# A change to a kernel

A Trainium2 kernel in raw Bass. Each change is traced through the code before it is run; then its result is given, and at the end why.

## The inputs

From the reference program:

~~~python
kernel_name = 'mk_vit_tower_d2_tok_img256_r4_e4b103'
~~~

The reference program's inputs, by name, type and shape:

~~~text
x: float32 [4, 3, 224, 224]
L0_tok_ln1_g: float32 [192]
L0_tok_ln1_b: float32 [192]
L0_tok_W1: float32 [192, 64]
L0_tok_b1: float32 [64]
L0_tok_ln2_g: float32 [64]
L0_tok_ln2_b: float32 [64]
L0_tok_Wp1: float32 [64, 64]
L0_tok_bp1: float32 [64]
L0_tok_lnp_g: float32 [64]
L0_tok_lnp_b: float32 [64]
L0_tok_Wp2: float32 [64, 64]
L0_tok_bp2: float32 [64]
L0_attn_wq: float32 [64, 64]
L0_attn_wk: float32 [64, 64]
L0_attn_wv: float32 [64, 64]
L0_attn_wa: float32 [64, 128]
L0_attn_wg: float32 [64, 64]
L0_attn_wo: float32 [64, 64]
L0_attn_gn_weight: float32 [64]
L0_attn_gn_bias: float32 [64]
L0_attn_bias: float32 [64]
L0_ffn_sW1: float32 [64, 64]
L0_ffn_sb1: float32 [64]
L0_ffn_sW2: float32 [64, 128]
L0_ffn_sb2: float32 [128]
L0_ffn_sW3: float32 [128, 64]
L0_ffn_sb3: float32 [64]
L0_ffn_eW1: float32 [4, 64, 128]
L0_ffn_eb1: float32 [4, 128]
L0_ffn_eW2: float32 [4, 128, 64]
L0_ffn_eb2: float32 [4, 64]
L0_ffn_eW3: float32 [4, 64, 64]
L0_ffn_eb3: float32 [4, 64]
L0_ffn_gW: float32 [64, 4]
L0_ffn_gb: float32 [4]
L1_attn_Q: float32 [8, 32, 64]
L1_attn_K: float32 [8, 32, 64]
L1_attn_VO: float32 [8, 64, 64]
L1_ffn_router_w: float32 [8, 64]
L1_ffn_w1: float32 [8, 64, 64]
L1_ffn_b1: float32 [8, 64]
L1_ffn_w2: float32 [8, 64, 64]
L1_ffn_b2: float32 [8, 64]
~~~

## The kernel

This version passes the check below. Parts that the changes do not touch are left out, as marked.

~~~python
from contextlib import ExitStack
import numpy as np
import concourse.bass as bass
from concourse import mybir
from concourse.alu_op_type import AluOpType as ALU
F32 = mybir.dt.float32
F32R = mybir.dt.float32r
ACT = mybir.ActivationFunctionType
AX = mybir.AxisListType
B, C, IMG, PS = 4, 3, 224, 8
NP = IMG // PS
TOK = NP * NP
HALF = TOK // 2
HCOL = NP // 2
D = 64
FEAT = C * PS * PS
KF = FEAT // 2
REP = 3
EPS = 1e-5
T = 112
NT = TOK // T
HEADS, R = 8, 32
HG = 4
NH = B * HEADS
LEAD = 12
E0, E1 = 4, 8
GT = 98
NGT = HALF // GT
HROWS = 98
GROUPS = 7
class Tally:
    def __init__(self, start=0):
        self.n, self.reg = start, 0
    def one(self):
        self.n += 1
        return 1
    def now(self):
        return self.reg + self.n
    def next(self):
        return self.reg + self.n + 1
def repeat(engine, start, stop, per, body):
    before = {t: t.n for t in per}
    with engine.Fori(start, stop) as i:
        for t, k in per.items():
            t.reg = (i - start) * k if start else i * k
        body(i)
        for t, k in per.items():
            assert t.n - before[t] == k, (t.n - before[t], k)
    for t, k in per.items():
        t.n, t.reg = before[t] + k * (stop - start), 0
TABLE_A = [("ident", 128), ("center", 128), ("mean", 128), ("w1", 2 * D), ("wp1", 128), ("wp2", 128),
# ... lines 52 to 58 left out
TABLE_B = [("ident", 128), ("center", 128), ("mean", 128), ("router", 2 * E1), ("mw1", E1 * 128),
           ("mw2", E1 * 128), ("mb2", 128), ("sel1", E1 * 128), ("idx1", E1), ("mb1", E1)]
def columns(table):
    at, out = 0, {}
    for name, n in table:
        out[name] = (at, at + n)
        at += n
    return out, at
COLS_A, WIDTH_A = columns(TABLE_A)
COLS_B, WIDTH_B = columns(TABLE_B)
def build(nc, x, table_a, table_b, out):
    ctx = ExitStack()
    with ctx:
        def sem(name):
            return ctx.enter_context(nc.semaphore(name))
        def sb(stack, name, shape, dt=F32):
            return stack.enter_context(nc.sbuf_tensor(name, shape, dt))
        wb = sb(ctx, "wb", [128, WIDTH_B])
        H = sb(ctx, "H", [128, B, HALF])
        xhat = sb(ctx, "xhat", [128, B, HALF])
        eps = sb(ctx, "eps", [128, 1])
        VB = sb(ctx, "VB", [128, HEADS, 2 * D + 2])
        XV = sb(ctx, "XV", [T, B, NT, D])
        reg1 = ExitStack()
        X = sb(reg1, "X", [T, C, PS, IMG])
# ... lines 84 to 102 left out
        QKH = sb(reg1, "QKH", [128, 2, B * 2, TOK], F32R)
        QKL = sb(reg1, "QKL", [128, 2, B * 2, TOK], F32R)
        reg2 = ExitStack()
# ... lines 106 to 108 left out
        XF = sb(reg2, "XF", [D, B, TOK])
        reg2.close()
        reg2 = ExitStack()
        Qs = sb(reg2, "Qs", [HROWS, 4, TOK], F32R)
        Ks = sb(reg2, "Ks", [HROWS, 4, TOK], F32R)
        XVs = sb(reg2, "XVs", [T, 4, NT * D])
        VBs = sb(reg2, "VBs", [128, 4, 2 * D + 2])
        PT = sb(reg2, "PT", [T, 2, TOK])
        CT = sb(reg2, "CT", [128, 4 * T])
        mx = sb(reg2, "mx", [T, NT])
        mhl = sb(reg2, "mhl", [T, 2 * NT], F32R)
        mT = sb(reg2, "mT", [2 * NT, T], F32R)
        zi = sb(reg2, "zi", [T, NT])
        part = sb(reg2, "part", [T, NT * D])
        OUT = sb(reg2, "OUT", [T, 2 * B, NT * D])
        reg2.close()
        reg1.close()
        reg1 = ExitStack()
        g1 = sb(reg1, "g1", [128, 2, E1, HALF])
        wT1 = sb(reg1, "wT1", [96, 2, HALF], F32R)
        sel1r = sb(reg1, "sel1r", [96, E1, 128], F32R)
        gate1 = Gate(lambda n, shape, dt=F32: sb(reg1, n, shape, dt), E1)
        sqm = sb(reg1, "sqm", [128, B, HALF])
        rsm = sb(reg1, "rsm", [128, B, HALF])
        OT = sb(reg1, "OT", [T, 2, 4, 128])
        reg1.close()
        row_store = [nc.dram_tensor(f"row_store{n}", (2, TOK), F32, kind="Internal").ap() for n in range(4)]
        P = ctx.enter_context(nc.psum_tensor("P", [128, 8, 512], F32))
        def bank(n, w=HALF):
            return P[:, n, 0:w]
        def A(name, rows=128):
            lo, hi = COLS_A[name]
            return wa[0:rows, lo:hi]
        def Bt(name, rows=128):
            lo, hi = COLS_B[name]
            return wb[0:rows, lo:hi]
        def col(name, n=0, rows=128):
            lo = COLS_A[name][0] + n
            return wa[0:rows, lo:lo + 1]
        def square_buf(S):
            return sqm if S == 5 else sq
        def rstd_buf(S):
            return rsm if S == 5 else rs
# ... lines 152 to 154 left out
        vec_step, act_step = sem("vec_step"), sem("act_step")
# ... lines 156 to 163 left out
        logits_full, expo_in, expo_out, gates_ready = (sem("logits_full"), sem("expo_in"), sem("expo_out"),
                                                       sem("gates_ready"))
        hid_full, hid_done = sem("hid_full"), sem("hid_done")
        wbc_full, wbc_done, moe_full = sem("wbc_full"), sem("wbc_done"), sem("moe_full")
        qk_full, qk_hi, qk_lo = sem("qk_full"), sem("qk_hi"), sem("qk_lo")
        xv_full, xv_done, slots_set = sem("xv_full"), sem("xv_done"), sem("slots_set")
        slot_in = [sem(f"slot_in{s}") for s in range(4)]
        mrow_in = [sem(f"mrow_in{s}") for s in range(4)]
        rows_out = sem("rows_out")
        max_full, max_done, mhl_ready = sem("max_full"), sem("max_done"), sem("mhl_ready")
        st_full, exp_done, av_done, ctx_done = sem("st_full"), sem("exp_done"), sem("av_done"), sem("ctx_done")
        proj_full, proj_done = sem("proj_full"), sem("proj_done")
        sums, join_full = sem("sums"), sem("join_full")
        out_full, out_copied, stored = sem("out_full"), sem("out_copied"), [sem(f"stored{b}") for b in range(B)]
        block = ctx.enter_context(nc.Block())
        H_AFTER = {GATE: 0, MOE0: B, ATT: 2 * B, MOE1: 3 * B}
        def hid_index():
            index, n = {}, 0
            for b in range(B + 1):
                if b >= 1:
# ... lines 184 to 210 left out
        def _(sync):
            for b in range(B):
                sync.dma_start(X[NP * b:NP * (b + 1), :, :, :].rearrange("i c p w -> i c (p w)"),
                               x[b].rearrange("c (i p) w -> i c (p w)", p=PS)).then_inc(pixels_in, 16)
            sync.dma_start(wb[:, :], table_b).then_inc(wb_in, 16)
            for b in range(B):
                sync.wait_ge(normed, 4 * ATT + b + 1)
                for h in range(2):
                    sync.dma_start(XF[:, b, h * HALF:(h + 1) * HALF],
                                   xhat[h * D:(h + 1) * D, b, :]).then_inc(xf_in[b], 16)
            sync.wait_ge(slots_set, 1)
            def fill(i, b, group, s):
                rows = slice(s * R, (s + 1) * R)
                for dst, src in ((Qs[0:R, s, :], QKH[rows, 0, i, :]), (Qs[R:2 * R, s, :], QKH[rows, 0, i, :]),
                                 (Qs[2 * R:3 * R, s, :], QKL[rows, 0, i, :]),
                                 (Ks[0:R, s, :], QKH[rows, 1, i, :]), (Ks[R:2 * R, s, :], QKL[rows, 1, i, :]),
                                 (Ks[2 * R:3 * R, s, :], QKH[rows, 1, i, :])):
                    sync.dma_start(dst.bitcast(F32), src.bitcast(F32)).then_inc(slot_in[s], 16)
                sync.dma_start(XVs[:, s, :], XV[:, b, :, :].rearrange("p t d -> p (t d)")).then_inc(slot_in[s], 16)
                sync.dma_start(VBs[:, s, :], VB[:, group * 4 + s, :]).then_inc(slot_in[s], 16)
            def max_rows(i, s):
                sync.wait_ge(max_done, 8 * (4 * i + s) + 8)
                n = 4 * i + s
                sync.dma_start(row_store[s].rearrange("r (t c) -> (r t) c", c=T), mT[:, :].bitcast(F32)).then_inc(rows_out, 16)
                sync.wait_ge(rows_out, 16 * n + 16)
                sync.dma_start(Qs[96:98, s, :].bitcast(F32), row_store[s]).then_inc(mrow_in[s], 16)
            for s in range(4):
                fill(0, 0, 0, s)
            max_rows(0, 0)
            def heads(i, b, group):
                for s in range(4):
                    max_rows(i + (s == 3), (s + 1) % 4)
                    sync.wait_ge(proj_full, 4 * i + s + 1)
                    fill(i + 1, b, group, s)
            def image(b):
                heads(2 * b, b, 1)
                heads(2 * b + 1, b + 1, 0)
            repeat(sync, 0, B - 1, {}, image)
            heads(2 * B - 2, B - 1, 1)
            for s in range(1, 4):
                max_rows(2 * B - 1, s)
            rows = out.rearrange("b (k i j) d -> b k i j d", k=REP, i=NP)
            for b in range(B):
                sync.wait_ge(out_copied, 2 * (b + 1))
                for k in range(REP):
                    for h in range(2):
                        for jj in range(4):
                            nct = 4 if jj < 2 else 3
                            dst = rows[b, k, :, :, :][:, h * HCOL + jj:h * HCOL + min(jj + 4 * (nct - 1) + 1, HCOL):4, :]
                            sync.dma_start(dst, OT[jj * NP:(jj + 1) * NP, b % 2, 0:nct, h * D:(h + 1) * D]).then_inc(stored[b], 16)
            for b in range(B):
                sync.wait_ge(stored[b], 16 * REP * 8)
        @block.scalar
        def _(scalar):
            scalar.dma_start(wa[:, :], table_a).then_inc(wa_in, 16)
            steps = Tally()
            def deviations(g, p):
                scalar.wait_ge(stats_ready, g + 1)
                nc.scalar.activation(sd[:, p, :], mv[:, p, :, 1], ACT.Sqrt, bias=eps[0:T, :]).then_inc(sd_ready, 1)
            def turned_patches(g, p):
                scalar.wait_ge(turned, g + 1)
                for k in range(2):
                    nc.scalar.activation(xT[:, p, k, :], P[0:KF, 2 * p + k, 0:4 * T], ACT.Identity,
                                         bias=col("ln1_b", k, KF), scale=col("ln1_g", k, KF)).then_inc(xT_ready, 1)
            def tokens_out(g, p):
                scalar.wait_ge(patch_full, g + 1)
                nc.scalar.activation(
                    state.rearrange("p b (j i) -> p b j i", i=NP)[:, :, bass.ds(2 * g, 2), :].rearrange("p b j i -> p j b i"),
                    P[:, 4 + p, 0:2 * T].rearrange("p (j b i) -> p j b i", j=2, b=B), ACT.Identity,
                    bias=col("b1")).then_inc(t0_done, 1)
# ... lines 281 to 285 left out
            def cycle(g, p):
                deviations(g + 1, 1 - p)
                turned_patches(g, p)
                tokens_out(g - 1, 1 - p)
            def two(i):
                cycle(2 * i + 1, 1)
                cycle(2 * i + 2, 0)
# ... lines 293 to 297 left out
            def norm(S):
                for b in range(B):
                    scalar.wait_ge(centred, 4 * S + b + 1)
                    nc.scalar.activation(square_buf(S)[:, b, :], bank(b), ACT.Square).then_inc(squared, 1)
                for b in range(B):
                    scalar.wait_ge(var_full, 4 * S + b + 1)
                    nc.scalar.activation(rstd_buf(S)[:, b, :], bank(4 + b), ACT.Ln, bias=eps[:, :]).then_inc(act_step, steps.one())
                for b in range(B):
                    scalar.wait_ge(act_step, steps.now() - (B - 1 - b))
                    nc.scalar.activation(rstd_buf(S)[:, b, :], rstd_buf(S)[:, b, :], ACT.Exp, scale=-0.5).then_inc(rstd_ready, 1)
            norm(TOK2)
            for b in range(B):
                scalar.wait_ge(main_full, b + 1)
                nc.scalar.activation(state[:, b, :], bank(b), ACT.Identity, bias=col("bp1")).then_inc(t1_ready, 1)
            norm(POOL3)
            for b in range(B):
# ... lines 314 to 316 left out
            for b in range(B):
                scalar.wait_ge(main_full, B + b + 1)
                nc.scalar.activation(H[:, b, :], bank(b), ACT.Identity, bias=col("bp2")).then_inc(h0_ready, 1)
            norm(GATE)
            for b in range(B):
                scalar.wait_ge(main_full, 2 * B + b + 1)
                nc.scalar.activation(act[:, b, :], bank(b), ACT.Silu).then_inc(silu_ready, 1)
            norm(MOE0)
            def exponents(gate, n):
                src, dst = (gate.dif, gate.ex) if n == 0 else (gate.d21, gate.e21)
                nc.scalar.activation(dst, src, ACT.Exp).then_inc(expo_out, 1)
            def hidden(key, dst, func, bias=None, rows=128, width=HALF):
                k = HID[key]
                scalar.wait_ge(hid_full, k + 1)
                nc.scalar.activation(dst, P[0:rows, k % 4, 0:width], func, **({} if bias is None else dict(bias=bias)))\
                  .then_inc(hid_done, 1)
# ... lines 333 to 354 left out
            for b in range(B):
# ... lines 356 to 361 left out
                nc.scalar.activation(XV[:, b, :, 0:D - 1], P[0:T, 4 + b, 0:NT * D].rearrange("p (t d) -> p t d", d=D)[:, :, 0:D - 1],
                                     ACT.Copy).then_inc(xv_done, 1)
            scalar.wait_ge(slots_set, 1)
            def exp_tile(k, p, first):
                scalar.wait_ge(st_full, k + 1)
                if not first:
                    scalar.wait_ge(av_done, k - 1)
                nc.scalar.activation(PT[:, p, :].rearrange("p (c n) -> p c n", c=2), P[0:T, 2 + 2 * p:4 + 2 * p, 0:HALF],
                                     ACT.Exp, scale=float(D) ** -0.5).then_inc(exp_done, 1)
            def context_out(n, first):
                scalar.wait_ge(av_done, 7 * n + 7)
                if not first:
                    scalar.wait_ge(proj_full, n)
                nc.scalar.activation(CT[:, 0:3 * T], P[:, 6, 0:3 * T], ACT.Copy).then_inc(ctx_done, 1)
                nc.scalar.activation(CT[0:D, 3 * T:4 * T], P[0:D, 6, 3 * T:4 * T], ACT.Copy).then_inc(ctx_done, 1)
            def four_heads(i, first=False):
                for s in range(4):
                    for u in range(NT):
                        n, step = 4 * i + s, 7 * s + u
                        exp_tile(7 * n + u, step % 2, first and step < 2)
                        if u == 0 and not (first and s == 0):
                            context_out(n - 1, first and s == 1)
            four_heads(0, True)
            repeat(scalar, 1, 8, {}, four_heads)
            context_out(NH - 1, False)
            norm(MOE1)
            scalar.wait_ge(expo_in, 3)
            exponents(gate1, 0)
            for b in range(B + 1):
                if b >= 1:
                    hidden(("wT1", b - 1), wT1[:, (b - 1) % 2, :], ACT.Copy, rows=96)
                if b < B:
                    if b >= 2:
                        scalar.wait_ge(moe_full, B + b - 1)
                    for e in range(E1):
                        hidden(("g1", b, e), g1[:, b % 2, e, :], ACT.Gelu, Bt("mb1")[:, e:e + 1])
            for b in range(B):
                scalar.wait_ge(out_full, b + 1)
                if b >= 2:
                    scalar.wait_ge(stored[b - 2], 16 * REP * 8)
                nc.scalar.activation(OT[:, b % 2, 0:3, :], P[0:T, 4 + b % 2, 0:3 * 128].rearrange("p (c n) -> p c n", c=3),
                                     ACT.Copy).then_inc(out_copied, 1)
                nc.scalar.activation(OT[0:56, b % 2, 3, :], P[0:56, 4 + b % 2, 3 * 128:4 * 128], ACT.Copy).then_inc(out_copied, 1)
        @block.tensor
        def _(pe):
            def mm(dst, lhsT, rhs, start=True, stop=True, **more):
                return nc.tensor.matmul(dst, lhsT, rhs, start=start, stop=stop, **more)
            pe.wait_ge(wa_in, 16)
            for h in range(2):
                last = mm(P[h * D:(h + 1) * D, 7, 0:HEADS * D], A("fold", D), A("vo", D))
            last.then_inc(vo_full, 1)
            def turn(g, p):
                pe.wait_ge(xn_ready, g + 1)
                for q in range(4):
                    for k in range(2):
                        last = nc.tensor.transpose(P[0:KF, 2 * p + k, q * T:(q + 1) * T], xn[:, p, q, k * KF:(k + 1) * KF],
                                                   A("ident", T)[:, 0:T])
                last.then_inc(turned, 1)
            def project(g, p):
                pe.wait_ge(xT_ready, 2 * g + 2)
                w1 = A("w1", KF).rearrange("p (k d) -> p k d", k=2)
                for k in range(2):
                    for h in range(2):
                        last = mm(P[h * D:(h + 1) * D, 4 + p, 0:2 * T], w1[:, k, :], xT[:, p, k, 2 * T * h:2 * T * (h + 1)],
                                  k == 0, k == 1)
                last.then_inc(patch_full, 1)
            turn(0, 0)
            def two(i):
                turn(2 * i + 1, 1)
                project(2 * i, 0)
                turn(2 * i + 2, 0)
                project(2 * i + 1, 1)
            repeat(pe, 0, 3, {}, two)
            project(6, 0)
            def norm(S, src, source, count):
                for b in range(B):
                    pe.wait_ge(source, count(b))
                    mm(bank(b), Bt("center"), src[:, b, :]).then_inc(centred, 1)
                for b in range(B):
                    pe.wait_ge(squared, 4 * S + b + 1)
                    mm(bank(4 + b), Bt("mean"), square_buf(S)[:, b, :]).then_inc(var_full, 1)
            pe.wait_ge(wb_in, 16)
            pe.wait_ge(vb_ready, 1)
            norm(TOK2, state, t0_done, lambda b: GROUPS)
            for b in range(B):
                pe.wait_ge(normed, 4 * TOK2 + b + 1)
                mm(bank(b), A("wp1"), xhat[:, b, :]).then_inc(main_full, 1)
            norm(POOL3, state, t1_ready, lambda b: b + 1)
            for b in range(B):
                pe.wait_ge(silu_ready, b + 1)
                mm(bank(b), A("wp2"), act[:, b, :]).then_inc(main_full, 1)
            norm(GATE, H, h0_ready, lambda b: b + 1)
            for b in range(B):
                pe.wait_ge(normed, 4 * GATE + b + 1)
                mm(bank(b), A("wg"), xhat[:, b, :]).then_inc(main_full, 1)
            pe.wait_ge(woy_ready, 1)
            for b in range(B):
                pe.wait_ge(silu_ready, B + b + 1)
                mm(bank(4 + b), woy[:, :], act[:, b, :]).then_inc(main_full, 1)
            norm(MOE0, H, h_ready, lambda b: b + 1)
            def logits(weights, E, S):
                pe.wait_ge(normed, 4 * S + B)
                for b in range(B):
                    for ct in range(NGT):
                        at = (b * NGT + ct) * 2 * E
                        last = mm(P[0:GT, 4, at:at + 2 * E], xhat[:, b, ct * GT:(ct + 1) * GT], weights)
                last.then_inc(logits_full, 1)
            def bank_of(key, first):
                k = HID[key]
                if k - 4 >= first:
                    pe.wait_ge(hid_done, k - 3)
                return k % 4
            def gate_rows(key, wsp, b, first):
                n = bank_of(key, first)
                for ct in range(NGT):
                    last = nc.tensor.transpose(P[0:96, n, ct * GT:(ct + 1) * GT], wsp[:, b * NGT + ct, :].bitcast(F32),
                                               Bt("ident", GT)[:, 0:GT])
                last.then_inc(hid_full, 1)
# ... lines 480 to 483 left out
            def first_layer(b):
                for e in range(E0):
                    for h in range(2):
                        mm(bank(bank_of(("l1", b, e, h), 0)), ew1[:, e, h, :], xhat[:, b, :]).then_inc(hid_full, 1)
                mm(bank(bank_of(("s1", b), 0)), A("sw1"), xhat[:, b, :]).then_inc(hid_full, 1)
            def broadcast_gate(sel, rows, n):
                if n >= 2:
                    pe.wait_ge(wbc_done, n - 1)
                mm(bank(5 + n % 2), sel, rows).then_inc(wbc_full, 1)
            logits(A("gw"), E0, MOE0)
            first_layer(0)
            for b in range(B):
# ... lines 496 to 502 left out
                for h in range(2):
                    mm(bank(bank_of(("s2", b, h), 0)), sw2[:, h, :], s1[:, :]).then_inc(hid_full, 1)
                if b == 0:
                    pe.wait_ge(gates_ready, 1)
# ... lines 507 to 527 left out
            for b in range(B):
                pe.wait_ge(normed, 4 * ATT + b + 1)
                for k in range(8):
                    if 8 * b + k >= 4:
                        pe.wait_ge(qk_lo, 8 * b + k - 3)
                    elif b == 0:
                        pe.wait_ge(normed, 4 * ATT + B)
                    mm(bank(k % 4), qk[:, k // 4, k // 2 % 2, k % 2, :], xhat[:, b, :]).then_inc(qk_full, 1)
                pe.wait_ge(xf_in[b], 32)
                for t in range(NT):
                    last = nc.tensor.transpose(P[0:T, 4 + b, t * D:(t + 1) * D], XF[:, b, t * T:(t + 1) * T],
                                               A("ident", D)[:, 0:D])
                last.then_inc(xv_full, 1)
            pe.wait_ge(xv_done, B)
            pe.wait_ge(qk_lo, 8 * B)
            def max_tile(i, s, t, first):
                if t == 0:
                    pe.wait_ge(slot_in[s], 128 * (i + 1))
                if not first:
                    pe.wait_ge(max_done, 8 * (4 * i + s) + t)
                for c in range(2):
                    last = mm(P[0:T, c, 0:HALF], Qs[0:96, s, t * T:(t + 1) * T], Ks[0:96, s, c * HALF:(c + 1) * HALF])
                last.then_inc(max_full, 1)
            def max_turn(i, s):
                pe.wait_ge(mhl_ready, 4 * i + s + 1)
                pe.wait_ge(max_done, 8 * (4 * i + s) + 7)
                nc.tensor.transpose(P[0:2 * NT, 0, 0:T], mhl[:, :].bitcast(F32), Bt("ident", T)[:, 0:T]).then_inc(max_full, 1)
            def score_tile(i, s, u, p, first):
                k = 7 * (4 * i + s) + u
                if u == 0:
                    pe.wait_ge(mrow_in[s], 16 * (i + 1))
                if not first:
                    pe.wait_ge(exp_done, k - 1)
                for c in range(2):
                    last = mm(P[0:T, 2 + 2 * p + c, 0:HALF], Ks[:, s, u * T:(u + 1) * T], Qs[:, s, c * HALF:(c + 1) * HALF])
                last.then_inc(st_full, 1)
            def context_tile(i, s, u, p, first):
                n = 4 * i + s
                if u == 0:
                    if not first:
                        pe.wait_ge(ctx_done, 2 * n)
                pe.wait_ge(exp_done, 7 * n + u + 1)
                tiles = PT[:, p, :].rearrange("p (t c) -> p t c", c=T)
                xv = XVs[:, s, u * D:(u + 1) * D]
                mm(P[0:D, 6, 0:4 * T], xv, tiles[:, 0:7:2, :], u == 0, u == NT - 1)
                mm(P[D:128, 6, 0:3 * T], xv, tiles[:, 1:6:2, :], u == 0, u == NT - 1).then_inc(av_done, 1)
            def head_out(i, s, first):
                n = 4 * i + s
                pe.wait_ge(ctx_done, 2 * n + 2)
                if not first:
                    pe.wait_ge(proj_done, n)
                for k in range(4):
                    w = 2 * D + 2 if k < 3 else D + 1
                    last = mm(P[0:T, 7, k * 130:k * 130 + w], CT[:, k * T:(k + 1) * T], VBs[:, s, 0:w])
                last.then_inc(proj_full, 1)
            def four_heads(i, first=False, final=False):
                for s in range(4):
                    for u in range(NT):
                        step = 7 * s + u
                        score_tile(i, s, u, step % 2, first and step < 2)
                        if not (first and step == 0):
                            before = step - 1
                            context_tile(i if before >= 0 else i - 1, before // 7 % 4, before % 7, before % 2,
                                         first and before < 7)
                        if u == 2:
                            if not (first and s == 0):
                                head_out(i if s else i - 1, (s - 1) % 4, first and s == 1)
                            if not (final and s == 3):
                                max_turn(i + (s == 3), (s + 1) % 4)
                        ahead = step + LEAD
                        if not (final and ahead >= 28):
                            max_tile(i + ahead // 28, ahead // 7 % 4, ahead % 7, False)
            for j in range(LEAD):
                if j == 7:
                    max_turn(0, 0)
                max_tile(0, j // 7, j % 7, j == 0)
            four_heads(0, first=True)
            repeat(pe, 1, 7, {}, four_heads)
            four_heads(7, final=True)
            context_tile(7, 3, 6, 1, False)
            head_out(7, 3, False)
            pe.wait_ge(sums, 3 * 2 * B)
            ident = Bt("ident", T)
            for b in range(B):
                for t in range(NT):
                    lo, hi = t * T, (t + 1) * T
                    pieces = []
# ... lines 615 to 627 left out
            def hidden_layer(b):
                for e in range(E1):
                    mm(bank(bank_of(("g1", b, e), HID1)), mw1[:, e, :], xhat[:, b, :]).then_inc(hid_full, 1)
            hidden_layer(0)
            for b in range(B):
# ... lines 633 to 664 left out
        def _(vector):
            steps = Tally()
            def own():
                vector.wait_ge(vec_step, steps.now())
            nc.vector.memset(eps[:, :], EPS).then_inc(eps_set, 1)
            nc.vector.memset(VB[:, :, :], 0.0).then_inc(vec_step, steps.one())
            nc.vector.memset(XV[:, :, :, :], 1.0)
            def pixels(g, q):
                return X.rearrange("p c r w -> p (c r) w")[:, :, bass.ds((q // 2 * HCOL + 2 * g + q % 2) * PS, PS)]
            def stats(g, p):
                for q in range(4):
                    nc.vector.bn_stats(bst[:, p, q, :], pixels(g, q)).then_inc(vec_step, steps.one())
            def moments(g, p):
                for q in range(4):
                    last = nc.vector.bn_aggr(mv[:, p, q, :], bst[:, p, q, :])
                last.then_inc(stats_ready, 1)
            def apply(g, p):
                vector.wait_ge(sd_ready, g + 1)
                nc.vector.reciprocal(ri[:, p, :], sd[:, p, :]).then_inc(vec_step, steps.one())
                own()
                for q in range(4):
                    last = nc.vector.tensor_scalar(xn[:, p, q, :].rearrange("p (r w) -> p r w", w=PS), pixels(g, q),
                                                   mv[:, p, q, 0:1], ri[:, p, q:q + 1], ALU.subtract, ALU.mult)
                last.then_inc(xn_ready, 1)
# ... lines 689 to 695 left out
            def cycle(g, p):
                stats(g + 1, 1 - p)
                apply(g, p)
                moments(g + 1, 1 - p)
            def two(i):
                cycle(2 * i + 1, 1)
                cycle(2 * i + 2, 0)
# ... lines 703 to 711 left out
            last.then_inc(vb_ready, 1)
            nc.vector.tensor_scalar(ycol[:, :], col("gn_w"), 0.0, col("gn_b"), ALU.mult, ALU.add).then_inc(vec_step, steps.one())
            own()
            nc.vector.tensor_scalar(woy[:, :], A("wo"), ycol[:, :], None, ALU.mult).then_inc(woy_ready, 1)
            nc.vector.tensor_copy(sel0r[:, :, :], A("sel0", 96).rearrange("p (e n) -> p e n", e=E0)).then_inc(sel0_ready, 1)
            def norm(S):
                for b in range(B):
                    vector.wait_ge(rstd_ready, 4 * S + b + 1)
                    ins = nc.vector.tensor_tensor(xhat[:, b, :], bank(b), rstd_buf(S)[:, b, :], ALU.mult)
                    if S == TOK2:
                        ins.then_inc(vec_step, steps.one())
                        own()
                        ins = nc.vector.tensor_scalar(xhat[:, b, :], xhat[:, b, :], col("ln2_g"), col("ln2_b"), ALU.mult, ALU.add)
                    ins.then_inc(normed, 1)
# ... lines 726 to 733 left out
            def tt(o, a, b_, op):
                nc.vector.tensor_tensor(o, a, b_, op).then_inc(vec_step, steps.one())
                own()
            def reduce(o, a, op):
                nc.vector.tensor_reduce(o, a, AX.X, op).then_inc(vec_step, steps.one())
                own()
            def gating(gate, E, bias, idx, pair_softmax, asked):
                N = B * NGT * 2
                wide = [GT, N, E]
                def over(r):
                    return r.unsqueeze(2).broadcast_to(wide)
# ... lines 745 to 752 left out
                reduce(gate.m[:, :], gate.ex, ALU.add)
                nc.vector.reciprocal(gate.m[:, :], gate.m[:, :]).then_inc(vec_step, steps.one())
                own()
                tt(gate.p[:, :, :], gate.ex, over(gate.m[:, :]), ALU.mult)
# ... lines 757 to 759 left out
                for r, s in zip(best, chosen):
# ... lines 761 to 765 left out
                    if r is best[0]:
                        nc.vector.scalar_tensor_tensor(gate.a[:, :, :], s, -2.0, probs, ALU.mult, ALU.add)\
                          .then_inc(vec_step, steps.one())
                        own()
                        probs = gate.a[:, :, :]
                if pair_softmax:
                    nc.vector.tensor_tensor(gate.d21, gate.v2[:, :], gate.v1[:, :], ALU.subtract).then_inc(expo_in, 1)
                    vector.wait_ge(expo_out, asked["exp"] + 1)
                    nc.vector.tensor_scalar(gate.m[:, :], gate.e21, 1.0, None, ALU.add).then_inc(vec_step, steps.one())
                    own()
                    nc.vector.reciprocal(gate.v1[:, :], gate.m[:, :]).then_inc(vec_step, steps.one())
                    own()
                    tt(gate.v2[:, :], gate.e21, gate.v1[:, :], ALU.mult)
                else:
                    tt(gate.m[:, :], gate.v1[:, :], gate.v2[:, :], ALU.add)
                    nc.vector.tensor_scalar(gate.m[:, :], gate.m[:, :], 1e-12, None, ALU.max).then_inc(vec_step, steps.one())
                    own()
                    nc.vector.reciprocal(gate.m[:, :], gate.m[:, :]).then_inc(vec_step, steps.one())
                    own()
                    tt(gate.v1[:, :], gate.v1[:, :], gate.m[:, :], ALU.mult)
# ... lines 786 to 790 left out
                hi, lo = gate.wsp[:, :, 0:2 * E], gate.wsp[:, :, 32:32 + 2 * E]
                nc.vector.tensor_copy(hi, w).then_inc(vec_step, steps.one())
                own()
                nc.vector.tensor_tensor(lo, w, hi.bitcast(F32), ALU.subtract).then_inc(gates_ready, 1)
            nc.vector.memset(gate0.wsp[:, :, :].bitcast(F32), 0.0).then_inc(vec_step, steps.one())
            own()
            gating(gate0, E0, A("gb", GT)[:, 0:E0], A("idx0", GT), True, {"logits": 1, "exp": 1})
            def times_gate(n, buf):
                vector.wait_ge(wbc_full, n + 1)
                nc.vector.tensor_tensor(buf, bank(5 + n % 2), buf, ALU.mult).then_inc(wbc_done, 1)
            for b in range(B):
                for e in range(E0):
                    times_gate(E0 * b + e, h2[:, e, :])
                vector.wait_ge(moe_full, b + 1)
                nc.vector.scalar_tensor_tensor(H[:, b, :], bank(7), col("sb3"), H[:, b, :], ALU.add, ALU.add)\
                  .then_inc(h_ready, 1)
            norm(ATT)
            for n in range(8 * B):
                b, k = n // 8, n % 8
                cols = (slice(None), k // 4, 2 * b + k // 2 % 2, slice(k % 2 * HALF, (k % 2 + 1) * HALF))
                vector.wait_ge(qk_hi, n + 1)
                nc.vector.tensor_tensor(QKL[cols], bank(k % 4), QKH[cols].bitcast(F32), ALU.subtract).then_inc(qk_lo, 1)
            vector.wait_ge(xv_done, B)
            nc.vector.memset(Ks[96:98, :, :].bitcast(F32), 1.0)
            nc.vector.memset(CT[D:128, 3 * T:4 * T], 0.0).then_inc(vec_step, steps.one())
            own()
            nc.vector.memset(CT[0:D, 3 * T:4 * T], 0.0).then_inc(slots_set, 1)
            def row_max(i, s, t):
                vector.wait_ge(max_full, 8 * (4 * i + s) + t + 1)
                nc.vector.tensor_reduce(mx[:, t:t + 1], P[0:T, 0:2, 0:HALF], AX.XY, ALU.max).then_inc(max_done, 1)
            def minus_max(i, s):
                vector.wait_ge(max_done, 8 * (4 * i + s) + 7)
                nc.vector.tensor_scalar(mhl[:, 0:NT], mx[:, :], -1.0, None, ALU.mult).then_inc(vec_step, steps.one())
                own()
                nc.vector.scalar_tensor_tensor(mhl[:, NT:2 * NT], mx[:, :], -1.0, mhl[:, 0:NT].bitcast(F32),
                                               ALU.mult, ALU.subtract).then_inc(mhl_ready, 1)
            def max_rows(i, s):
                vector.wait_ge(max_full, 8 * (4 * i + s) + 8)
                nc.vector.tensor_copy(mT[:, :], P[0:2 * NT, 0, 0:T]).then_inc(max_done, 1)
            def divide(i, s):
                vector.wait_ge(proj_full, 4 * i + s + 1)
                got = P[0:T, 7, 0:NT * (D + 1)].rearrange("p (t d) -> p t d", d=D + 1)
                nc.vector.reciprocal(zi[:, :], got[:, :, D]).then_inc(vec_step, steps.one())
                own()
                over = zi[:, :].unsqueeze(2).broadcast_to([T, NT, D])
                dst = OUT[:, i, :] if s == 0 else part[:, :]
                nc.vector.tensor_tensor(dst.rearrange("p (t d) -> p t d", d=D), got[:, :, 0:D], over, ALU.mult)\
                  .then_inc(proj_done, 1)
                vector.wait_ge(proj_done, 4 * i + s + 1)
                if s:
                    nc.vector.tensor_tensor(OUT[:, i, :], OUT[:, i, :], part[:, :], ALU.add).then_inc(sums, 1)
                    vector.wait_ge(sums, 3 * i + s)
            def four_heads(i, first=False, final=False):
                for s in range(4):
                    for u in range(NT):
                        ahead = 7 * s + u + LEAD
                        if u == 3 and not (first and s == 0):
                            divide(i if s else i - 1, (s - 1) % 4)
                        if u == 2 and not (final and s == 3):
                            max_rows(i + (s == 3), (s + 1) % 4)
                        if not (final and ahead >= 28):
                            row_max(i + ahead // 28, ahead // 7 % 4, ahead % 7)
                            if u == 1:
                                minus_max(i + ahead // 28, ahead // 7 % 4)
            for j in range(LEAD):
                if j == 7:
                    minus_max(0, 0)
                    max_rows(0, 0)
                row_max(0, j // 7, j % 7)
            four_heads(0, first=True)
            repeat(vector, 1, 7, {steps: 4 * 2}, four_heads)
            four_heads(7, final=True)
            divide(7, 3)
            for b in range(B):
                vector.wait_ge(join_full, b + 1)
                nc.vector.tensor_tensor(H[:, b, :], bank(b), H[:, b, :], ALU.add).then_inc(h_ready, 1)
            nc.vector.tensor_copy(sel1r[:, :, :], Bt("sel1", 96).rearrange("p (e n) -> p e n", e=E1)).then_inc(sel1_ready, 1)
            nc.vector.memset(gate1.wsp[:, :, :].bitcast(F32), 0.0).then_inc(vec_step, steps.one())
            own()
            norm(MOE1)
            gating(gate1, E1, None, Bt("idx1", GT), False, {"logits": 2, "exp": 3})
            for b in range(B):
# ... lines 873 to 875 left out
                tt(xhat[:, b, :], bank(7), xhat[:, b, :], ALU.add)
                nc.vector.tensor_tensor(H[:, b, :], xhat[:, b, :], H[:, b, :], ALU.add).then_inc(h_ready, 1)
class Gate:
    def __init__(self, tile, E):
        N = B * NGT * 2
        wide = {n: tile(f"gate{E}_{n}", [GT, N, E]) for n in ("a", "dif", "ex", "p", "s1", "s2")}
        flat = {n: tile(f"gate{E}_{n}", [GT, N]) for n in ("m", "v1", "v2", "d21", "e21")}
        self.a, self.p, self.s1, self.s2 = wide["a"], wide["p"], wide["s1"], wide["s2"]
        self.dif, self.ex = wide["dif"][:, :, :], wide["ex"][:, :, :]
        self.m, self.v1, self.v2 = flat["m"], flat["v1"], flat["v2"]
        self.d21, self.e21 = flat["d21"][:, :], flat["e21"][:, :]
        self.wsp = tile(f"gate{E}_wsp", [GT, B * NGT, 96], F32R)
def kernel(**inputs):
# ... lines 889 to 895 left out
    def table(cols, width, blocks):
        t = np.zeros((128, width), np.float32)
        for name, value in blocks.items():
            lo, hi = cols[name]
            t[0:value.shape[0], lo:hi] = value.reshape(value.shape[0], hi - lo)
        return t
    def diag(w):
        m = np.zeros((128, 2 * w.shape[1]), np.float32)
        m[0:D, 0:w.shape[1]] = w
        m[D:128, w.shape[1]:] = w
        return m
    def side(w):
        m = np.zeros((128, 2, w.shape[1]), np.float32)
        m[0:D, 0] = w
        m[D:128, 1] = w
        return m
    def twice(v):
        return np.concatenate([v, v]).reshape(128, 1)
    def features(v):
        v = v.reshape(PS * PS, C, -1).transpose(1, 0, 2).reshape(2, KF, -1)
        return v.transpose(1, 0, 2)
    def selectors(E):
        m = np.zeros((96, E, 128), np.float32)
        for e in range(E):
            for h in range(2):
                m[h * E + e, e, h * D:(h + 1) * D] = 1
                m[32 + h * E + e, e, h * D:(h + 1) * D] = 1
        return m
    def gate_biases(v):
        E = v.shape[0]
        m = np.zeros((96, 128), np.float32)
        for h in range(2):
            for r in (0, 32):
                m[r + h * E:r + (h + 1) * E, h * D:(h + 1) * D] = v
        return m
# ... lines 931 to 940 left out
    table_a = table(COLS_A, WIDTH_A, common | {
# ... lines 942 to 946 left out
        "sel0": selectors(E0), "gb": np.tile(moe0["gb"], (128, 2)),
        "idx0": np.tile(np.arange(E0, 0, -1, dtype=np.float32), (128, 1)),
# ... lines 949 to 955 left out
    table_b = table(COLS_B, WIDTH_B, common | {
        "router": diag(moe1["router_w"].T), "mw1": np.stack([diag(moe1["w1"][e]) for e in range(E1)], 1),
        "mw2": np.stack([diag(moe1["w2"][e]) for e in range(E1)], 1), "mb2": gate_biases(moe1["b2"]),
        "sel1": selectors(E1), "idx1": np.tile(np.arange(E1, 0, -1, dtype=np.float32), (128, 1)),
# ... lines 960 to 962 left out
    aps = [nc.dram_tensor(n, v.shape, F32, kind="ExternalInput").ap() for n, v in arrays.items()]
    result = nc.dram_tensor("out", (B, REP * TOK, D), F32, kind="ExternalOutput").ap()
# ... lines 965 to 968 left out
~~~

## The check

Each version is built for the chip and then run in the instruction-level simulator with its race detector on. The run must end, and the outputs must be finite and agree with the reference within bounds. A version can fail by a data race, a semaphore race, a deadlock, NaN or inf, wrong values, a read of memory that it has not written, or a refusal by the build. The simulator fills memory that was never written with NaN and refuses most reads of bytes that still belong to an earlier tile.

## Change 1, to the kernel above

~~~diff
--- before.py
+++ after.py
@@ -22,6 +22,7 @@
 HEADS, R = 8, 32
 HG = 4
 NH = B * HEADS
+TURN = 3
 LEAD = 12
 E0, E1 = 4, 8
 GT = 98
@@ -115,11 +116,12 @@
         VBs = sb(reg2, "VBs", [128, 4, 2 * D + 2])
         PT = sb(reg2, "PT", [T, 2, TOK])
         CT = sb(reg2, "CT", [128, 4 * T])
-        mx = sb(reg2, "mx", [T, NT])
+        mx = sb(reg2, "mx", [T, 2, NT])
+        mxf = sb(reg2, "mxf", [T, NT])
         mhl = sb(reg2, "mhl", [T, 2 * NT], F32R)
         mT = sb(reg2, "mT", [2 * NT, T], F32R)
         zi = sb(reg2, "zi", [T, NT])
-        part = sb(reg2, "part", [T, NT * D])
+        part = sb(reg2, "part", [T, 2, NT * D])
         OUT = sb(reg2, "OUT", [T, 2 * B, NT * D])
         reg2.close()
         reg1.close()
@@ -171,6 +173,7 @@
         mrow_in = [sem(f"mrow_in{s}") for s in range(4)]
         rows_out = sem("rows_out")
         max_full, max_done, mhl_ready = sem("max_full"), sem("max_done"), sem("mhl_ready")
+        turn_full, turn_done = sem("turn_full"), sem("turn_done")
         st_full, exp_done, av_done, ctx_done = sem("st_full"), sem("exp_done"), sem("av_done"), sem("ctx_done")
         proj_full, proj_done = sem("proj_full"), sem("proj_done")
         sums, join_full = sem("sums"), sem("join_full")
@@ -229,7 +232,7 @@
                 sync.dma_start(XVs[:, s, :], XV[:, b, :, :].rearrange("p t d -> p (t d)")).then_inc(slot_in[s], 16)
                 sync.dma_start(VBs[:, s, :], VB[:, group * 4 + s, :]).then_inc(slot_in[s], 16)
             def max_rows(i, s):
-                sync.wait_ge(max_done, 8 * (4 * i + s) + 8)
+                sync.wait_ge(turn_done, 4 * i + s + 1)
                 n = 4 * i + s
                 sync.dma_start(row_store[s].rearrange("r (t c) -> (r t) c", c=T), mT[:, :].bitcast(F32)).then_inc(rows_out, 16)
                 sync.wait_ge(rows_out, 16 * n + 16)
@@ -372,8 +375,7 @@
                 scalar.wait_ge(av_done, 7 * n + 7)
                 if not first:
                     scalar.wait_ge(proj_full, n)
-                nc.scalar.activation(CT[:, 0:3 * T], P[:, 6, 0:3 * T], ACT.Copy).then_inc(ctx_done, 1)
-                nc.scalar.activation(CT[0:D, 3 * T:4 * T], P[0:D, 6, 3 * T:4 * T], ACT.Copy).then_inc(ctx_done, 1)
+                nc.scalar.activation(CT[:, :], P[:, 6, 0:4 * T], ACT.Copy).then_inc(ctx_done, 1)
             def four_heads(i, first=False):
                 for s in range(4):
                     for u in range(NT):
@@ -402,6 +404,16 @@
                 nc.scalar.activation(OT[:, b % 2, 0:3, :], P[0:T, 4 + b % 2, 0:3 * 128].rearrange("p (c n) -> p c n", c=3),
                                      ACT.Copy).then_inc(out_copied, 1)
                 nc.scalar.activation(OT[0:56, b % 2, 3, :], P[0:56, 4 + b % 2, 3 * 128:4 * 128], ACT.Copy).then_inc(out_copied, 1)
+        @block.gpsimd
+        def _(pool):
+            def heads(i, first=False):
+                for s in range(1, 4):
+                    pool.wait_ge(proj_done, 4 * i + s + 1)
+                    if not (first and s == 1):
+                        pool.wait_ge(sums, 3 * i + s - 1)
+                    nc.gpsimd.tensor_tensor(OUT[:, i, :], OUT[:, i, :], part[:, s % 2, :], ALU.add).then_inc(sums, 1)
+            heads(0, True)
+            repeat(pool, 1, 2 * B, {}, heads)
         @block.tensor
         def _(pe):
             def mm(dst, lhsT, rhs, start=True, stop=True, **more):
@@ -540,18 +552,15 @@
                 last.then_inc(xv_full, 1)
             pe.wait_ge(xv_done, B)
             pe.wait_ge(qk_lo, 8 * B)
-            def max_tile(i, s, t, first):
-                if t == 0:
+            def max_tile(i, s, t, c, first=False):
+                if t == 0 and c == 0:
                     pe.wait_ge(slot_in[s], 128 * (i + 1))
                 if not first:
-                    pe.wait_ge(max_done, 8 * (4 * i + s) + t)
-                for c in range(2):
-                    last = mm(P[0:T, c, 0:HALF], Qs[0:96, s, t * T:(t + 1) * T], Ks[0:96, s, c * HALF:(c + 1) * HALF])
-                last.then_inc(max_full, 1)
+                    pe.wait_ge(max_done, 14 * (4 * i + s) + 2 * t + c - 1)
+                mm(P[0:T, c, 0:HALF], Qs[0:96, s, t * T:(t + 1) * T], Ks[0:96, s, c * HALF:(c + 1) * HALF]).then_inc(max_full, 1)
             def max_turn(i, s):
                 pe.wait_ge(mhl_ready, 4 * i + s + 1)
-                pe.wait_ge(max_done, 8 * (4 * i + s) + 7)
-                nc.tensor.transpose(P[0:2 * NT, 0, 0:T], mhl[:, :].bitcast(F32), Bt("ident", T)[:, 0:T]).then_inc(max_full, 1)
+                nc.tensor.transpose(P[0:2 * NT, 0, 0:T], mhl[:, :].bitcast(F32), Bt("ident", T)[:, 0:T]).then_inc(turn_full, 1)
             def score_tile(i, s, u, p, first):
                 k = 7 * (4 * i + s) + u
                 if u == 0:
@@ -565,7 +574,7 @@
                 n = 4 * i + s
                 if u == 0:
                     if not first:
-                        pe.wait_ge(ctx_done, 2 * n)
+                        pe.wait_ge(ctx_done, n)
                 pe.wait_ge(exp_done, 7 * n + u + 1)
                 tiles = PT[:, p, :].rearrange("p (t c) -> p t c", c=T)
                 xv = XVs[:, s, u * D:(u + 1) * D]
@@ -573,7 +582,7 @@
                 mm(P[D:128, 6, 0:3 * T], xv, tiles[:, 1:6:2, :], u == 0, u == NT - 1).then_inc(av_done, 1)
             def head_out(i, s, first):
                 n = 4 * i + s
-                pe.wait_ge(ctx_done, 2 * n + 2)
+                pe.wait_ge(ctx_done, n + 1)
                 if not first:
                     pe.wait_ge(proj_done, n)
                 for k in range(4):
@@ -584,23 +593,31 @@
                 for s in range(4):
                     for u in range(NT):
                         step = 7 * s + u
+                        ahead = step + LEAD
+                        more = not (final and ahead >= 28)
+                        tile = (i + ahead // 28, ahead // 7 % 4, ahead % 7)
                         score_tile(i, s, u, step % 2, first and step < 2)
+                        if u == TURN and not (final and s == 3):
+                            pe.wait_ge(max_done, 14 * (4 * i + s + 1) + 14 + 4 * (not (final and s == 2)) - 1)
+                            max_turn(i + (s == 3), (s + 1) % 4)
+                            pe.wait_ge(turn_done, 4 * i + s + 2)
+                        if more:
+                            max_tile(*tile, 0)
                         if not (first and step == 0):
                             before = step - 1
                             context_tile(i if before >= 0 else i - 1, before // 7 % 4, before % 7, before % 2,
                                          first and before < 7)
-                        if u == 2:
-                            if not (first and s == 0):
-                                head_out(i if s else i - 1, (s - 1) % 4, first and s == 1)
-                            if not (final and s == 3):
-                                max_turn(i + (s == 3), (s + 1) % 4)
-                        ahead = step + LEAD
-                        if not (final and ahead >= 28):
-                            max_tile(i + ahead // 28, ahead // 7 % 4, ahead % 7, False)
+                        if u == 2 and not (first and s == 0):
+                            head_out(i if s else i - 1, (s - 1) % 4, first and s == 1)
+                        if more:
+                            max_tile(*tile, 1)
             for j in range(LEAD):
-                if j == 7:
+                if j == 9:
+                    pe.wait_ge(max_done, 2 * 9 - 1)
                     max_turn(0, 0)
-                max_tile(0, j // 7, j % 7, j == 0)
+                    pe.wait_ge(turn_done, 1)
+                for c in range(2):
+                    max_tile(0, j // 7, j % 7, c, j == 0)
             four_heads(0, first=True)
             repeat(pe, 1, 7, {}, four_heads)
             four_heads(7, final=True)
@@ -811,54 +828,61 @@
                 vector.wait_ge(qk_hi, n + 1)
                 nc.vector.tensor_tensor(QKL[cols], bank(k % 4), QKH[cols].bitcast(F32), ALU.subtract).then_inc(qk_lo, 1)
             vector.wait_ge(xv_done, B)
-            nc.vector.memset(Ks[96:98, :, :].bitcast(F32), 1.0)
-            nc.vector.memset(CT[D:128, 3 * T:4 * T], 0.0).then_inc(vec_step, steps.one())
-            own()
-            nc.vector.memset(CT[0:D, 3 * T:4 * T], 0.0).then_inc(slots_set, 1)
-            def row_max(i, s, t):
-                vector.wait_ge(max_full, 8 * (4 * i + s) + t + 1)
-                nc.vector.tensor_reduce(mx[:, t:t + 1], P[0:T, 0:2, 0:HALF], AX.XY, ALU.max).then_inc(max_done, 1)
+            nc.vector.memset(P[D:128, 6, 3 * T:4 * T], 0.0)
+            nc.vector.memset(Ks[96:98, :, :].bitcast(F32), 1.0).then_inc(slots_set, 1)
+            def row_max(i, s, t, c):
+                vector.wait_ge(max_full, 14 * (4 * i + s) + 2 * t + c + 1)
+                nc.vector.tensor_reduce(mx[:, c, t:t + 1], bank(c)[0:T, :], AX.X, ALU.max).then_inc(max_done, 1)
             def minus_max(i, s):
-                vector.wait_ge(max_done, 8 * (4 * i + s) + 7)
-                nc.vector.tensor_scalar(mhl[:, 0:NT], mx[:, :], -1.0, None, ALU.mult).then_inc(vec_step, steps.one())
+                vector.wait_ge(max_done, 14 * (4 * i + s) + 14)
+                nc.vector.tensor_tensor(mxf[:, :], mx[:, 0, :], mx[:, 1, :], ALU.max).then_inc(vec_step, steps.one())
                 own()
-                nc.vector.scalar_tensor_tensor(mhl[:, NT:2 * NT], mx[:, :], -1.0, mhl[:, 0:NT].bitcast(F32),
+                nc.vector.tensor_scalar(mhl[:, 0:NT], mxf[:, :], -1.0, None, ALU.mult).then_inc(vec_step, steps.one())
+                own()
+                nc.vector.scalar_tensor_tensor(mhl[:, NT:2 * NT], mxf[:, :], -1.0, mhl[:, 0:NT].bitcast(F32),
                                                ALU.mult, ALU.subtract).then_inc(mhl_ready, 1)
             def max_rows(i, s):
-                vector.wait_ge(max_full, 8 * (4 * i + s) + 8)
-                nc.vector.tensor_copy(mT[:, :], P[0:2 * NT, 0, 0:T]).then_inc(max_done, 1)
+                vector.wait_ge(turn_full, 4 * i + s + 1)
+                nc.vector.tensor_copy(mT[:, :], P[0:2 * NT, 0, 0:T]).then_inc(turn_done, 1)
             def divide(i, s):
-                vector.wait_ge(proj_full, 4 * i + s + 1)
+                n = 4 * i + s
+                vector.wait_ge(proj_full, n + 1)
                 got = P[0:T, 7, 0:NT * (D + 1)].rearrange("p (t d) -> p t d", d=D + 1)
                 nc.vector.reciprocal(zi[:, :], got[:, :, D]).then_inc(vec_step, steps.one())
                 own()
                 over = zi[:, :].unsqueeze(2).broadcast_to([T, NT, D])
-                dst = OUT[:, i, :] if s == 0 else part[:, :]
+                dst = OUT[:, i, :] if s == 0 else part[:, s % 2, :]
+                if s == 3:
+                    vector.wait_ge(sums, 3 * i + 1)
+                elif s and not (isinstance(i, int) and i == 0):
+                    vector.wait_ge(sums, 3 * i + (s == 2) - (s == 1))
                 nc.vector.tensor_tensor(dst.rearrange("p (t d) -> p t d", d=D), got[:, :, 0:D], over, ALU.mult)\
                   .then_inc(proj_done, 1)
-                vector.wait_ge(proj_done, 4 * i + s + 1)
-                if s:
-                    nc.vector.tensor_tensor(OUT[:, i, :], OUT[:, i, :], part[:, :], ALU.add).then_inc(sums, 1)
-                    vector.wait_ge(sums, 3 * i + s)
             def four_heads(i, first=False, final=False):
                 for s in range(4):
                     for u in range(NT):
                         ahead = 7 * s + u + LEAD
+                        more = not (final and ahead >= 28)
+                        tile = (i + ahead // 28, ahead // 7 % 4, ahead % 7)
+                        if u == TURN and not (final and s == 3):
+                            max_rows(i + (s == 3), (s + 1) % 4)
+                        if more:
+                            row_max(*tile, 0)
                         if u == 3 and not (first and s == 0):
                             divide(i if s else i - 1, (s - 1) % 4)
-                        if u == 2 and not (final and s == 3):
-                            max_rows(i + (s == 3), (s + 1) % 4)
-                        if not (final and ahead >= 28):
-                            row_max(i + ahead // 28, ahead // 7 % 4, ahead % 7)
+                        if more:
+                            row_max(*tile, 1)
                             if u == 1:
                                 minus_max(i + ahead // 28, ahead // 7 % 4)
             for j in range(LEAD):
                 if j == 7:
                     minus_max(0, 0)
+                if j == 9:
                     max_rows(0, 0)
-                row_max(0, j // 7, j % 7)
+                for c in range(2):
+                    row_max(0, j // 7, j % 7, c)
             four_heads(0, first=True)
-            repeat(vector, 1, 7, {steps: 4 * 2}, four_heads)
+            repeat(vector, 1, 7, {steps: 4 * 3}, four_heads)
             four_heads(7, final=True)
             divide(7, 3)
             for b in range(B):
~~~

### Trace

1. The hunks, in order.
   - `TURN = 3` is new.
   - `mx` becomes `[T, 2, NT]`, `mxf` is new, and `part` becomes `[T, 2, NT * D]`.
   - Semaphores `turn_full` and `turn_done` are new.
   - Sync `max_rows` waits on `turn_done` instead of `max_done`.
   - Scalar `context_out` becomes one copy of `P[:, 6, 0:4 * T]` to `CT`, so `ctx_done` rises once per head.
   - A gpsimd block is added. It adds `part[:, s % 2, :]` into `OUT` and increments `sums`.
   - PE `max_tile` is split by `c` into halves on banks 0 and 1. `max_turn` drops its `max_done` wait and increments `turn_full`.
   - PE `ctx_done` thresholds are halved.
   - PE `four_heads` and the `LEAD` loop get explicit waits around the turn.
   - Vector: memset of `P[D:128, 6, 3 * T:4 * T]`, `row_max` per half, `minus_max` through `mxf`, `max_rows` on the turn semaphores, a `divide` that leaves the add to the pool, a new loop order, and `steps: 4 * 3`.

2. Shapes and space. `mx`, `mxf` and `part` grow by 28 + 28 + 1792 bytes per partition, which is small, and the total cannot be formed because lines are left out. `bank(c)[0:T, :]` is [112, HALF] with HALF = 392, which fits a bank. The pool operands are SBUF fp32, so the rule that GpSimd cannot touch PSUM is kept.

3. Does the new `CT` copy read unwritten PSUM? The region is rows 64 to 127, columns 336 to 447 of bank 6. `nc.vector.memset(P[D:128, 6, 3 * T:4 * T], 0.0)` writes it after `vector.wait_ge(xv_done, B)`, so the XV reads of banks 4 to 7 are over. The context matmul on rows 64 to 127 writes only `0:3 * T`. Its start flag clears written-bits and leaves data alone, as the Trainium skill's PSUM page states. The zeros survive every head, and ScalarE may read them. The matmuls on bank 6 come after `exp_done`, whose activations come after `slots_set`. The increment sits on the next Vector instruction, and ACT/DVE queues are strict FIFO. Contents are right.

4. `ctx_done` counts. Each `context_out(n)` gives one increment. `context_tile` for head n at u = 0 waits for n, so head n-1 was copied, and `head_out` waits for n + 1. Both match one increment per head.

5. Half-tile counts. The half for head n, tile t, half c has index m = 14n + 2t + c. `row_max` waits for `max_full` of m + 1 and increments `max_done`. PE waits for `max_done` of m - 1, so half m - 2 on the same bank has been reduced. For m = 2 the wait is 1, which holds. m = 0 and 1 have no wait, and the banks are free after `qk_lo` of 8 * B. The only increments of `max_done` are now in `row_max`, because `max_rows` moved to `turn_done`.

6. Prelude turn. At j = 9 PE has issued tiles 0 to 8, which is 18 halves. `pe.wait_ge(max_done, 2 * 9 - 1)` asks for 17. Vector executes `minus_max(0, 0)` at j = 7 on `max_done` 14, then both halves of tiles 7 and 8, giving 18. The wait of 17 covers half 16, the last reader of bank 0. The transpose then gives `turn_full` = 1. Vector's `max_rows(0, 0)` at j = 9 copies it and gives `turn_done` = 1, and PE goes on with half 18. After j = 11, 24 halves have been issued and reduced.

7. The main loop, i = 0, s = 0.
   - u = 0: ahead = 12, halves 24 and 25.
   - u = 1: ahead = 13, halves 26 and 27. Vector then runs `minus_max(0, 1)`, waiting for 14 + 14 = 28, which is met, so `mhl_ready` = 2.
   - u = 2: ahead = 14, halves 28 and 29. PE has now issued 30 halves, so `max_done` can reach 30 at most.
   - u = 3: `score_tile`, then `u == TURN`.

8. What does PE wait for at u = 3? The line is `pe.wait_ge(max_done, 14 * (4 * i + s + 1) + 14 + 4 * (not (final and s == 2)) - 1)`. With i = 0, s = 0 and `final` False it is 14 + 14 + 4 - 1 = 31. Only 30 halves have been issued. Half 30 (tile 15, c = 0) comes from `max_tile(*tile, 0)`, which is placed after this wait in PE's stream, and so is half 31. Thirty issued halves cannot give 31 increments.

9. Could Vector raise it some other way? At u = 3 Vector is at `max_rows(0, 1)`, `vector.wait_ge(turn_full, 2)`. That needs the transpose in PE's `max_turn`, which also follows the wait for 31. Even past it, `row_max` would need `max_full` of 31. Vector, PE and then sync (`turn_done` 2) all stop. The `+ 4` fits two whole tiles past the head, a turn at u = 4, and the prelude's 17 = 14 + 4 - 1 has exactly those two extra tiles. At u = 3 only one extra tile has been issued, so 29 is the last value that bank 0 needs, and 31 is out of reach.

10. Does anything earlier stop or race? Scores at u = 0 wait for `mrow_in[0]` of 16, which follows `turn_done` 1 through sync. `exp_tile` has no wait of its own on the turn, and score banks 2 to 5 are handled as before. `mT` is rewritten by `max_rows(0, 1)` only after PE passed `mrow_in[0]`, so the row DMA has read it. `mhl` is rewritten at u = 1, after the prelude's `turn_full` 1 reached Vector. Nothing fails before step 3.

11. The pool handoff, never reached. Divisions start at step 10. `part[:, 1, :]` is read by the add for s = 3 of i - 1, which takes `sums` to 3i. The division for s = 1 of i waits only for 3i - 1 from `3 * i + (s == 2) - (s == 1)`, so that write would not be ordered after the read. For s = 2 the wait is 3i + 1, more than the 3i - 1 its buffer needs. This is a possible race from i = 1 on, but it lies beyond the stop. The Vector `steps` count of 3 per head (two in `minus_max`, one in `divide`) matches `4 * 3`.

12. Weighing. The wait for 31 with 30 possible increments is certain on every schedule and is met at the fourth step of the first head. The `part` overwrite would come later and never gets to run. The forecast is a hang: PE on `max_done`, Vector on `turn_full`, sync on `turn_done`.

Verdict before the run: it deadlocks (chance of passing: 2 in 100).

### Result

The version deadlocked.

~~~text
DeadlockException: Deadlock detected!
simulate(): machine quiescent with 18 timeline(s) still parked — deadlock:
  core 0 I-1033: parked on SemWait { wait: SyncWait { sync_type: semaphore, id: 161, ant_name: Some("st_full"), wait_mode: sem_ge_imm, wait_value: Some(5), wait_reg: None }, receive_overhead_ns: 4 }
  core 0 I-118: parked on SemWait { wait: SyncWait { sync_type: semaphore, id: 160, ant_name: Some("turn_done"), wait_mode: sem_ge_reg, wait_value: None, wait_reg: Some("SP_tmp_115") }, receive_overhead_ns: 0 }
  core 0 I-1421: parked on SemWait { wait: SyncWait { sync_type: semaphore, id: 166, ant_name: Some("proj_done"), wait_mode: sem_ge_imm, wait_value: Some(2), wait_reg: None }, receive_overhead_ns: 35 }
  core 0 I-2106: parked on SemWait { wait: SyncWait { sync_type: semaphore, id: 157, ant_name: Some("max_done"), wait_mode: sem_ge_imm, wait_value: Some(31), wait_reg: None }, receive_overhead_ns: 12 }
  core 0 I-4094: parked on SemWait { wait: SyncWait { sync_type: semaphore, id: 159, ant_name: Some("turn_full"), wait_mode: sem_ge_imm, wait_value: Some(2), wait_reg: None }, receive_overhead_ns: 7 }
[cut]
~~~

## Trying a fix

Steps 8 and 9: `max_done` 31 is PE's turn wait with 30 halves issued, leaving Vector at `turn_full` 2; the message is cut. The prefix needs `+ 2`, keeping `TURN = 3`. Step 11's `part` race is mended too: `s == 1` must wait for `3 * i`, `s == 2` for `3 * i - 1`.

~~~diff
--- before.py
+++ after.py
@@ -599,5 +599,5 @@
                         score_tile(i, s, u, step % 2, first and step < 2)
                         if u == TURN and not (final and s == 3):
-                            pe.wait_ge(max_done, 14 * (4 * i + s + 1) + 14 + 4 * (not (final and s == 2)) - 1)
+                            pe.wait_ge(max_done, 14 * (4 * i + s + 1) + 14 + 2 * (not (final and s == 2)) - 1)
                             max_turn(i + (s == 3), (s + 1) % 4)
                             pe.wait_ge(turn_done, 4 * i + s + 2)
@@ -856,5 +856,5 @@
                     vector.wait_ge(sums, 3 * i + 1)
                 elif s and not (isinstance(i, int) and i == 0):
-                    vector.wait_ge(sums, 3 * i + (s == 2) - (s == 1))
+                    vector.wait_ge(sums, 3 * i - (s == 2))
                 nc.vector.tensor_tensor(dst.rearrange("p (t d) -> p t d", d=D), got[:, :, 0:D], over, ALU.mult)\
                   .then_inc(proj_done, 1)
~~~

The first turn now waits for 29 of 30 issued halves, which covers half 28, the last on bank 0. The final turn waits for 447 of 448. The `sums` wait of `3 * i` needs only divisions already made, so it cannot stop Vector. The remaining risks are the zeros kept in bank 6 under the context matmuls' start flag and the new pool handoff, neither yet exercised. Both recount cleanly, so a pass is likely. Chance of passing: 88 in 100.

The patched version passed the check.

The run confirms the wait for 29 and its form for later heads; it was not run on a chip. The patch cures the deadlock and gives up no part of the change. The `sums` hunk was not run alone, so the race it mends is not proven by a run. "The first turn now waits for 29" holds for the main loop; the first turn of all, in the `LEAD` loop, waits for `2 * 9 - 1`, which is 17.

## Why change 1 failed

The deciding rule is counting in the code: a wait is never met if reaching its count needs an increment that itself depends on the waiting engine getting past that wait. Before the change the turn came at u = 2, right after the head's seventh tile, and `max_turn` waited for `8 * (4 * i + s) + 7`, exactly that tile. Vector made the add itself and waited on `sums` before it went on, which guarded `part`. A chip would hang as well, since the semaphore could never reach the threshold.

The trace in hindsight. The forecast was right. Steps 7 and 8 decided it, and step 9's value for bank 0 is the one the patched version waits for.

Step 11 named a second fault, the missing order between the pool's read of `part[:, 1, :]` and Vector's next write of it. The patched version has that order, but the race was never seen in a run. The passing run bears out that steps 3 to 5, on the bank 6 zeros, `ctx_done` and the half counts, hide no fault that the check sees.

To carry over. When a tile is split into halves and a turn is moved within a software-pipelined loop, count the increments that the waiting engine has itself made possible before each new wait, and compare that with the threshold. Derive the threshold from the last use of the bank about to be overwritten.
